# A change to a kernel

A Trainium2 kernel in raw Bass for eight cores. Each change is traced through the code before it is run; then its result is given, and at the end why.

## The inputs

From the reference program:

~~~python
kernel_name = 'mk_hybrid_d2_jaxref_r8_1127d9'
~~~

The reference program's inputs, by name, type and shape, before any split over the cores:

~~~text
L0_attn_a_resid_pre: float32 [8, 256, 256]
L0_attn_a_Wq: float32 [2048, 256]
L0_attn_a_Wk: float32 [2048, 256]
L0_attn_a_Wv: float32 [2048, 256]
L0_attn_a_Wo: float32 [256, 2048]
L0_attn_b_attn_norm_w: float32 [256]
L0_attn_b_Wq: float32 [256, 256]
L0_attn_b_Wk: float32 [256, 256]
L0_attn_b_Wv: float32 [256, 256]
L0_attn_b_Wg: float32 [256, 256]
L0_attn_b_Wo: float32 [256, 256]
L0_attn_b_conv_wq: float32 [256, 4]
L0_attn_b_conv_wk: float32 [256, 4]
L0_attn_b_conv_wv: float32 [256, 4]
L0_attn_b_gnorm_w: float32 [32]
L0_attn_b_mlp_norm_w: float32 [256]
L0_attn_b_W_gate: float32 [256, 704]
L0_attn_b_W_down: float32 [352, 256]
L0_ffn_router_w: float32 [16, 256]
L0_ffn_w_gate: float32 [16, 256, 176]
L0_ffn_w_up: float32 [16, 256, 176]
L0_ffn_w_down: float32 [16, 176, 256]
L0_ffn_sh_gate: float32 [256, 704]
L0_ffn_sh_up: float32 [256, 704]
L0_ffn_sh_down: float32 [704, 256]
L0_ffn_sh_gate_w: float32 [256, 1]
L1_attn_a_Wq: float32 [2048, 256]
L1_attn_a_Wk: float32 [2048, 256]
L1_attn_a_Wv: float32 [2048, 256]
L1_attn_a_Wg: float32 [2048, 256]
L1_attn_a_Wo: float32 [256, 2048]
L1_attn_a_Ws1: float32 [16, 256]
L1_attn_a_Ws2: float32 [1024, 16]
L1_attn_a_bs2: float32 [1024]
L1_attn_a_g_norm_weight: float32 [128]
L1_attn_b_norm_w: float32 [256]
L1_attn_b_select_proj_w: float32 [256, 256]
L1_attn_b_select_proj_b: float32 [256]
L1_attn_b_select_gate: float32 [256]
L1_attn_b_x_proj_w: float32 [384, 256]
L1_attn_b_dt_proj_w: float32 [256, 128]
L1_attn_b_dt_proj_b: float32 [256]
L1_attn_b_A_log: float32 [256, 128]
L1_attn_b_D_param: float32 [256]
L1_attn_b_out_proj_w: float32 [256, 256]
L1_ffn_gate_w: float32 [8, 256]
L1_ffn_w1: float32 [8, 176, 256]
L1_ffn_w2: float32 [8, 256, 176]
L1_ffn_w3: float32 [8, 176, 256]
L1_ffn_sw1: float32 [352, 256]
L1_ffn_sw2: float32 [256, 352]
L1_ffn_sw3: float32 [352, 256]
~~~

## The kernel

This version passes the check below. Parts that the changes do not touch are left out, as marked.

~~~python
from contextlib import ExitStack
import numpy as np
import concourse.bass as bass
from concourse import mybir
F32 = mybir.dt.float32
BF16 = mybir.dt.bfloat16
F32R = mybir.dt.float32r
ALU = mybir.AluOpType
ACT = mybir.ActivationFunctionType
AX = mybir.AxisListType.X
P = 128
CORES = 8
S, D = 256, 256
KC = D // P
# ... lines 15 to 17 left out
class Chain:
    def __init__(self, eng, sem):
        self.eng, self.sem, self.k = eng, sem, 0
# ... lines 21 to 23 left out
    def wait(self, carrier=None):
        self.eng.wait_ge(self.sem, self.k)
        if carrier is not None:
            self.eng.memset(carrier, 0.0)
# ... lines 28 to 36 left out
class Loads:
# ... lines 38 to 61 left out
    def start(self, eng):
        for view, src, arrived in self.first:
            eng.dma_start(view, src).then_inc(arrived, 16)
class Shared:
    def __init__(self, nc, ctx, dram):
        self.nc, self.ctx, self.dram = nc, ctx, dram
        sb = lambda name, shape, dt=F32: ctx.enter_context(nc.sbuf_tensor(name, shape, dt))
        self.x = sb("x", [P, CT, D])
        self.xn = sb("xn", [P, CT, D])
        self.xT = sb("xT", [P, KC, S])
# ... lines 72 to 101 left out
    def wait_normed(self, eng):
        eng.wait_ge(self.normed, CT * self.norms)
def dve_layer_norm(nc, sh, dve, chain, x, x_taken, root_eps=None):
# ... lines 105 to 107 left out
    chain.wait(carrier=sh.scratch[:, :])
# ... lines 109 to 128 left out
def pe_residual(nc, sh, out):
    nc.tensor.matmul(out, sh.ident[:, :], sh.x[:, :, :], start=True, stop=False, skip_group_check=True)
# ... lines 131 to 135 left out
        last = nc.scalar.activation(x, out, ACT.Copy)
    last.then_inc(sh.x_taken, 1)
    sh.takes += 1
def pool_rstd(nc, sh, pool, roots=1):
# ... lines 140 to 142 left out
def pe_three(nc, bank, highs, lows, start, stop, **kw):
    nc.tensor.matmul(bank, highs[0], highs[1], start=start, stop=False, **kw)
    nc.tensor.matmul(bank, highs[0], lows[1], start=False, stop=False, **kw)
    return nc.tensor.matmul(bank, lows[0], highs[1], start=False, stop=stop, **kw)
def pool_low(nc, value, high, low):
    return nc.gpsimd.tensor_tensor(low, value, high.bitcast(F32), ALU.subtract)
def pe_features(nc, src, ident, banks, done):
    for kc in range(KC):
# ... lines 151 to 153 left out
def pe_normed_features(nc, sh, pe, banks, done, root=False):
# ... lines 155 to 157 left out
        for kc in range(KC):
# ... lines 159 to 161 left out
def pe_stay_busy(nc, sh, bank, products):
    source = sh.ident[:, :].rearrange("p (a t) -> p a t", a=1).broadcast_to([P, 4, P])
    for _ in range(products):
        nc.tensor.matmul(bank.rearrange(BANK4[len(bank.shape)], t=P), sh.ident[:, :], source, start=True, stop=True,
                         skip_group_check=True)
# ... lines 167 to 169 left out
    sh.ident_ready = sh.sem("ld_ident")
# ... lines 171 to 194 left out
def l0_attention_loads(sh):
    d, loads = sh.dram, Loads(sh.block_inputs)
    loads.keys, loads.keys_in = loads.constant(d["a0_keys"], [P, CAUSAL])
    loads.w, loads.w_in = loads.ring(d["a0_w"], A0_HEADS, A0_RING, 4 * D)
    return loads
def l0_attention_block(nc, sh, loads, following):
# ... lines 201 to 205 left out
    RING = A0_RING
    SPLIT = 6
    SLOPES = [2.0 ** (-8.0 * (h + 1) / H) for h in range(H)]
    s = lambda name: sh.sem(f"a0_{name}")
    w_in, keys = loads.w_in, loads.keys
# ... lines 211 to 216 left out
    with ExitStack() as ctx:
        sb = lambda name, shape, dt=F32: ctx.enter_context(nc.sbuf_tensor(f"a0_{name}", shape, dt))
        ps = lambda name, shape: ctx.enter_context(nc.psum_tensor(f"a0_{name}", shape, F32))
        w = loads.w.rearrange("p r (a m) -> p r a m", a=4)
        w_h, w_l = (sb(f"w_{n}", [P, SPLIT, 4, D], F32R) for n in "hl")
# ... lines 222 to 235 left out
        def _(sp):
            sh.wait_normed(sp)
            sh.clear_old(sp)
            for h in range(RING, H):
                sp.wait_ge(qk_low, h - RING + 1)
                sp.wait_ge(vo_low, h - RING + 1)
                sp.dma_start(loads.w[:, h % RING, :], d["a0_w"][h]).then_inc(w_in[h][0], 16)
            following.start(sp)
        @block.tensor
        def _(pe):
            def project_qk(h):
# ... lines 247 to 250 left out
                for a in range(2):
                    for kc in range(KC):
                        last = pe_three(nc, qkb[h % 2][:, a, :], (part(w_h, a, kc), x_h[:, kc, :]),
                                        (part(w_l, a, kc), x_l[:, kc, :]), kc == 0, kc == KC - 1)
                last.then_inc(qk_done, 1)
            def project_v(pair, j):
# ... lines 257 to 261 left out
                for kc in range(KC):
                    tokens = slice(j * P, (j + 1) * P)
                    last = pe_three(nc, vb[pair % 2][:, j, :].rearrange("p (a e) -> p a e", a=2),
                                    (x_h[:, kc, tokens], both(w_h, kc)), (x_l[:, kc, tokens], both(w_l, kc)),
                                    kc == 0, kc == KC - 1, skip_group_check=True)
                last.then_inc(v_done, 1)
            def scores(h):
# ... lines 269 to 272 left out
                for half, (c0, c1) in enumerate(QCOLS):
                    last = nc.tensor.matmul(score[h % 2][:, c0:c1], q[:, h % 2, half * P:(half + 1) * P],
                                            k[:, h % 2, 0:(half + 1) * P], start=True, stop=True, skip_group_check=True)
# ... lines 276 to 282 left out
            def values(h):
# ... lines 284 to 287 left out
                nc.tensor.matmul(zb[:, 0, :], v[:, h // 2 % 2, 0, h % 2, :], probsT[:, h % 2, 0:S], start=True, stop=False,
                                 skip_group_check=True)
                nc.tensor.matmul(zb[:, 0, P:S], v[:, h // 2 % 2, 1, h % 2, :], probsT[:, h % 2, S:CAUSAL], start=False, stop=True,
                                 skip_group_check=True).then_inc(z_done, 1)
            def output(h):
                pe.wait_ge(z_ready, h + 1)
                pe.wait_ge(vo_low, h + 1)
                for j in range(CT):
                    tokens = slice(j * P, (j + 1) * P)
                    last = pe_three(nc, out[:, j, :], (z_h[:, h % 2, tokens], w_h[:, h % SPLIT, 3, :]),
                                    (z_l[:, h % 2, tokens], w_l[:, h % SPLIT, 3, :]),
                                    False, h == H - 1, skip_group_check=True)
# ... lines 300 to 327 left out
        def _(act):
            def high_qk(h):
                act.wait_ge(*w_in[h])
                if h >= SPLIT:
                    act.wait_ge(qk_done, h - SPLIT + 1)
                nc.scalar.activation(w_h[:, h % SPLIT, 0:2, :], w[:, h % RING, 0:2, :], ACT.Copy).then_inc(qk_high, 1)
            def high_vo(h):
                if h >= SPLIT:
                    act.wait_ge(wo_done, h - SPLIT + 1)
                nc.scalar.activation(w_h[:, h % SPLIT, 2:4, :], w[:, h % RING, 2:4, :], ACT.Copy).then_inc(vo_high, 1)
# ... lines 338 to 386 left out
        def _(pool):
            def low_qk(h):
                pool.wait_ge(qk_high, h + 1)
                pool_low(nc, w[:, h % RING, 0:2, :], w_h[:, h % SPLIT, 0:2, :], w_l[:, h % SPLIT, 0:2, :]).then_inc(qk_low, 1)
# ... lines 391 to 409 left out
        def _(dve):
            chain = sh.chain
            def low_vo(h):
                dve.wait_ge(vo_high, h + 1)
                nc.vector.tensor_tensor(w_l[:, h % SPLIT, 2:4, :], w[:, h % RING, 2:4, :],
                                        w_h[:, h % SPLIT, 2:4, :].bitcast(F32), ALU.subtract).then_inc(vo_low, 1)
# ... lines 416 to 472 left out
def ffn_loads(sh, weights, router, sel, experts, n_tiles, shared, gated):
    loads = Loads(sh.ffn_inputs)
    loads.router, loads.router_in = loads.constant(router, [P, KC, experts + gated])
    loads.w, loads.w_in = loads.ring(weights, n_tiles, FFN_RING, 2 * KC * P + D)
    loads.onehot, loads.onehot_in = loads.constant(sel, [P, (n_tiles - shared) * P], BF16)
    return loads
def ffn_block(nc, sh, loads, following, table_next, root_eps, tag, weights, experts, top, n_tiles, shared, gated):
    E, T, SHARED = experts, n_tiles, shared
    R = E + gated
# ... lines 482 to 487 stand in the diff
    w, w_in, rt, onehot = loads.w, loads.w_in, loads.router, loads.onehot
    xT_banked, xT_even, xT_odd, x_high, x_low = s("xT_banked"), s("xT_even"), s("xT_odd"), s("x_high"), s("x_low")
    logits_done, shifted, exps_done, parts_ready = s("logits"), s("shifted"), s("exps"), s("parts")
    shares_banked, shares_ready, shared_added = s("shares_banked"), s("shares"), s("shared_added")
    w_high, w_low, half_done = s("w_high"), s("w_low"), s("half_done")
    gu_done, silu_done, act_done, bcast_done = s("gu_done"), s("silu_done"), s("act_done"), s("bcast_done")
    hidden_done, hidden_high, hidden_low = s("hidden_done"), s("hidden_high"), s("hidden_low")
    down_done, init, x_final = s("down_done"), s("init"), s("x_final")
    with ExitStack() as ctx:
        sb = lambda name, shape, dt=F32: ctx.enter_context(nc.sbuf_tensor(f"{tag}_{name}", shape, dt))
        ps = lambda name, shape, dt=F32: ctx.enter_context(nc.psum_tensor(f"{tag}_{name}", shape, dt))
        GU = 2 * KC * P
        w_h, w_l = sb("w_h", [P, SPLITS, GU + D], F32R), sb("w_l", [P, SPLITS, GU + D], F32R)
# ... lines 501 to 506 stand in the diff
        parts = sb("parts", [P, CT, P], BF16)
        shares = sb("shares", [P, S], BF16)
        gu = [ps(f"gu{i}", [P, 2, S]) for i in range(BANKS)]
        bcast = [ps(f"bcast{i}", [P, 2 * S]) for i in range(2)]
        out = [ps(f"out{j}", [P, D]) for j in range(CT)]
        routed = lambda i, n: bcast[1][:, 64 * i:64 * i + CT * n].rearrange("p (j r) -> p j r", j=CT)
        logits, exps, rest, share, left = routed(0, R), routed(1, R), routed(2, E + pad), routed(3, E), routed(4, E)
        total = bcast[1][:, 64 * 5:64 * 5 + CT]
        turned = bcast[0][:, 0:S // 2].bitcast(BF16)
# ... lines 516 to 524 stand in the diff
        def _(sp):
# ... lines 526 to 532 stand in the diff
                rows = sh.dram["out"].rearrange("(j p) d -> p j d", p=P)
                for j in range(CT):
                    sp.wait_ge(x_final, j + 1)
                    sp.dma_start(rows[:, j, :], sh.x[:, j, :]).then_inc(sh.out_done, 16)
        @block.tensor
# ... lines 538 to 568 stand in the diff
            pe_normed_features(nc, sh, pe, (gu[0][:, 0, :], gu[1][:, 0, :]), xT_banked)
            if not gated:
                for j in range(CT):
                    nc.tensor.matmul(out[j][:, :], sh.ident[:, :], sh.x[:, j, :], start=True, stop=False, skip_group_check=True)
            pe.wait_ge(xT_even, 1)
            pe.wait_ge(xT_odd, 1)
            pe.wait_ge(*loads.router_in)
            for j in range(CT):
                for kc in range(KC):
                    last = nc.tensor.matmul(logits[:, j, :], sh.xT[:, kc, j * P:(j + 1) * P], rt[:, kc, :],
                                            start=kc == 0, stop=kc == KC - 1, skip_group_check=True)
            last.then_inc(logits_done, 1)
            pe.wait_ge(x_low, KC)
            for t in range(AHEAD):
                gate_up(t)
            for t in range(T):
                if t + AHEAD < T:
                    gate_up(t + AHEAD)
                if t == SHARED - 1:
                    pe.wait_ge(shares_ready, 1)
                    pe.wait_ge(*loads.onehot_in)
                    broadcast(SHARED)
                    broadcast(SHARED + 1)
                if t >= SHARED and t + 2 < T:
                    broadcast(t + 2)
                project(t)
                if t == SHARED - 2:
# ... lines 596 to 599 left out
            pe_stay_busy(nc, sh, bcast[(T - SHARED) % 2][:, :], 3 if following.first else 0)
        @block.scalar
        def _(act):
            def high(t):
                act.wait_ge(*w_in[t])
                if t >= SPLITS:
                    act.wait_ge(down_done, t - SPLITS + 1)
                nc.scalar.activation(w_h[:, t % SPLITS, :], w[:, t % RING, :], ACT.Copy).then_inc(w_high, 1)
            def silu(t):
                act.wait_ge(gu_done, t + 1)
                if t >= BANKS:
                    act.wait_ge(hidden_done, t - BANKS + 1)
                nc.scalar.activation(act_g[:, t % BANKS, :], gu[t % BANKS][:, 0, :], ACT.Silu).then_inc(silu_done, 1)
            def high_hidden(t):
                act.wait_ge(hidden_done, t + 1)
                if t >= HIDDEN:
# ... lines 616 to 642 stand in the diff
                if t + AHEAD < T:
                    silu(t + AHEAD)
            if table_next:
                act_first_table(nc, sh)
            if following.first and not gated:
                act_finish(nc, sh, act, [(sh.x[:, j, :], out[j][:, :]) for j in range(CT)])
        @block.gpsimd
        def _(pool):
            nc.gpsimd.memset(parts[:, :, :], 0.0).then_inc(init, 1)
# ... lines 652 to 661 stand in the diff
        def _(dve):
            chain = sh.chain
            link = chain.link
            def wide(v, n):
                return v.rearrange("p (j a) -> p j a", a=1).broadcast_to([P, CT, n])
# ... lines 667 to 673 stand in the diff
                                            ALU.mult).then_inc(act_done, 1)
# ... lines 675 to 684 stand in the diff
                link(nc.vector.tensor_reduce(total[:, :], exps[:, :, 0:E], AX, ALU.add))
                link(nc.vector.reciprocal(inv[:, :], total[:, :]))
                link(nc.vector.tensor_tensor(probs[:, :, 0:E], exps[:, :, 0:E], wide(inv[:, :], E), ALU.mult),
                     carrier=sh.scratch[:, :])
                for j in range(CT):
                    chain.mark(nc.vector.max(best[:, j, :], probs[:, j, :]))
# ... lines 691 to 712 left out
            nc.vector.tensor_copy(sh.xT[:, 1, :], gu[1][:, 0, :]).then_inc(xT_odd, 1)
            for kc in range(KC):
                dve.wait_ge(x_high, kc + 1)
                nc.vector.tensor_tensor(x_l[:, kc, :], gu[kc][:, 0, :], x_h[:, kc, :].bitcast(F32), ALU.subtract).then_inc(x_low, 1)
# ... lines 717 to 719 left out
                link(nc.vector.tensor_scalar(logit[:, :, E], logits[:, :, E], -1.0, None, ALU.mult))
            nc.vector.tensor_tensor(logit[:, :, 0:E], logits[:, :, 0:E], wide(top1[:, :], E), ALU.subtract).then_inc(shifted, 1)
            dve.wait_ge(init, 2)
            dve.wait_ge(exps_done, 1)
            best_of()
# ... lines 725 to 736 stand in the diff
                if gated and t == SHARED - 1:
                    dve.wait_ge(down_done, SHARED)
                    for j in range(CT):
                        nc.vector.scalar_tensor_tensor(out=sh.x[:, j, :], in0=out[j][:, :], scalar=gate[:, j:j + 1],
                                                       in1=sh.x[:, j, :], op0=ALU.mult, op1=ALU.add).then_inc(shared_added, 1)
                if t + AHEAD < T:
                    activate(t + AHEAD)
                if t == SHARED - 2:
                    dve.wait_ge(shares_banked, 1)
                    nc.vector.tensor_copy(shares[:, :], turned).then_inc(shares_ready, 1)
                    weigh(SHARED)
            banked = ((half_done, 1), (down_done, T))
# ... lines 749 to 767 left out
def retention_loads(sh):
    d, loads = sh.dram, Loads(sh.block_inputs)
    c = loads.constant
    loads.cols, loads.cols_in = c(d["rt_cols"], [P, KC, 3 * RT_TAPS + 3])
# ... lines 772 to 779 left out
def retention_block(nc, sh, loads, following):
    H, DK, TAPS, EPS, MT = RT_HEADS, D // RT_HEADS, RT_TAPS, 1e-5, RT_MT
# ... lines 782 to 787 left out
    w_high, w_low = s("w_high"), s("w_low")
# ... lines 789 to 796 left out
    gate_done, act_ready, hidden_ready, down_done = s("gate_done"), s("act_ready"), s("hidden_ready"), s("down_done")
    with ExitStack() as ctx:
        sb = lambda name, shape, dt=F32: ctx.enter_context(nc.sbuf_tensor(f"rt_{name}", shape, dt))
        ps = lambda name: ctx.enter_context(nc.psum_tensor(f"rt_{name}", [P, 2, 2 * S], F32))
        wqkvg, wo, w_gate, w_down = loads.wqkvg, loads.wo, loads.w_gate, loads.w_down
        swap, rope, decay, cols = loads.swap, loads.rope, loads.decay, loads.cols
# ... lines 803 to 806 left out
        w_h, w_l = (sb(f"w_{n}", [P, 3, KC, D], F32R) for n in "hl")
# ... lines 808 to 821 left out
        act_g = sb("act_g", [P, MT, S])
# ... lines 823 to 825 left out
        both = lambda bank: bank[:, :, 0:S]
# ... lines 827 to 835 left out
        def _(pe):
# ... lines 837 to 840 left out
            for a, bank in enumerate((Bk, C, E)):
                pe.wait_ge(w_low, a + 1)
                for m in range(KC):
                    for kc in range(KC):
                        cols_m = slice(m * P, (m + 1) * P)
                        last = pe_three(nc, bank[:, m, 0:S], (w_h[:, a, kc, cols_m], x_h[:, kc, :]),
                                        (w_l[:, a, kc, cols_m], x_l[:, kc, :]), kc == 0, kc == KC - 1)
# ... lines 848 to 852 left out
            def convolve_v(j):
                pe.wait_ge(raw_ready, 3)
                for m in range(KC):
                    for i in range(TAPS):
                        last = nc.tensor.matmul(E[:, j, m * P:(m + 1) * P], raw[:, 2, m, j * P + i:(j + 1) * P + i],
                                                taps[:, m, i, :], start=i == 0, stop=i == TAPS - 1, skip_group_check=True)
# ... lines 859 to 863 left out
            def scores(m):
# ... lines 865 to 867 left out
                for kb in range(CT):
                    for i in range(HT):
                        rows = slice(DK * i, DK * (i + 1))
                        last = nc.tensor.matmul(score[i][:, kb * S:kb * S + S - kb * P], turned[rows, 1, m, kb * P:(kb + 1) * P],
                                                turned[rows, 0, m, kb * P:S], start=True, stop=True, skip_group_check=True)
                        if kb == CT - 1:
                            last.then_inc(a_done, 1)
            def values(m):
                pe.wait_ge(a_ready, HT * (m + 1))
                for kb in range(CT):
                    for i in range(HT):
                        h = HT * m + i
                        last = nc.tensor.matmul(E[DK * i:DK * (i + 1), m, kb * P:S], v[:, kb, h * DK:(h + 1) * DK],
                                                ad[:, i, (0, S)[kb]:(S, CAUSAL)[kb]], start=kb == 0, stop=kb == CT - 1,
                                                skip_group_check=True)
# ... lines 883 to 894 left out
            for j in range(CT):
                for kc in range(KC):
                    last = nc.tensor.matmul(A[:, j, 0:D], sh.xT[:, kc, j * P:(j + 1) * P], wqkvg[:, 3, kc, :],
# ... lines 898 to 915 left out
            for kc in range(KC):
                pe.wait_ge(turned_ready, kc + 1)
                for j in range(CT):
                    last = nc.tensor.matmul(A[:, j, 0:D], featT[:, kc, j * P:(j + 1) * P], wo_scaled[:, kc, :],
                                            start=kc == 0, stop=kc == KC - 1, skip_group_check=True)
# ... lines 921 to 935 left out
            for j in range(CT):
                nc.tensor.matmul(E[:, j, 0:D], sh.ident[:, :], sh.x[:, j, :], start=True, stop=False, skip_group_check=True)
                nc.tensor.matmul(E[:, j, 0:D], sh.ident[:, :], hh[:, j, :], start=False, stop=False, skip_group_check=True)
            for t in range(MT):
                pe.wait_ge(hidden_ready, t + 1)
                for j in range(CT):
                    last = nc.tensor.matmul(E[:, j, 0:D], act_g[:, t, j * P:(j + 1) * P], w_down[:, t, :],
                                            start=False, stop=t == MT - 1, skip_group_check=True)
            last.then_inc(down_done, 1)
            pe_stay_busy(nc, sh, A[:, 0, :], 3)
        @block.scalar
        def _(act):
# ... lines 948 to 952 left out
            for a in range(3):
                nc.scalar.activation(w_h[:, a, :, :], wqkvg[:, a, :, :], ACT.Copy).then_inc(w_high, 1)
            act.wait_ge(*loads.cols_in)
            act.wait_ge(init, 1)
            for kc in range(KC):
                act.wait_ge(xT_banked, kc + 1)
                nc.scalar.activation(x_h[:, kc, :], A[:, kc, 0:S], ACT.Copy, scale=cols[:, kc, 12:13]).then_inc(x_high, 1)
            for kc in range(KC):
                act.wait_ge(x_low, kc + 1)
                last = nc.scalar.activation(sh.xT[:, kc, :], A[:, kc, 0:S], ACT.Copy, scale=cols[:, kc, 12:13])
# ... lines 963 to 987 left out
            for kc in range(KC):
                last = nc.scalar.activation(featT[:, kc, :], Bk[:, kc, 0:S], ACT.Copy, scale=cols[:, kc, 13:14])
            last.then_inc(turned_ready, 1)
            for t, bank in enumerate((A, Bk, C)):
                act.wait_ge(gate_done, t + 1)
                nc.scalar.activation(act_g[:, t, :], bank[:, 0, 0:S], ACT.Silu).then_inc(act_ready, 1)
# ... lines 994 to 996 left out
        def _(pool):
# ... lines 998 to 1002 left out
            for a in range(3):
                pool.wait_ge(w_high, a + 1)
                pool_low(nc, wqkvg[:, a, :, :], w_h[:, a, :, :], w_l[:, a, :, :]).then_inc(w_low, 1)
            pool.wait_ge(*loads.cols_in)
            for m in range(KC):
                for i in range(TAPS):
                    last = nc.gpsimd.tensor_scalar(taps[:, m, i, :], sh.ident[:, :], cols[:, m, 2 * TAPS + i:2 * TAPS + i + 1],
# ... lines 1010 to 1012 left out
            for kc in range(KC):
                last = nc.gpsimd.tensor_scalar(wo_scaled[:, kc, :], wo[:, kc, :], cols[:, kc, 14:15], 1.0, ALU.mult, ALU.mult)
# ... lines 1015 to 1026 left out
        def _(dve):
# ... lines 1028 to 1036 left out
            for kc in range(KC):
                dve.wait_ge(x_high, kc + 1)
                nc.vector.scalar_tensor_tensor(out=x_l[:, kc, :], in0=A[:, kc, 0:S], scalar=cols[:, kc, 12:13],
                                               in1=x_h[:, kc, :].bitcast(F32), op0=ALU.mult,
                                               op1=ALU.subtract).then_inc(x_low, 1)
            for a in range(2):
                dve.wait_ge(raw_ready, a + 1)
                for i in range(TAPS):
                    for m in range(KC):
                        tap = cols[:, m, a * TAPS + i:a * TAPS + i + 1]
# ... lines 1047 to 1094 left out
            for t, bank in enumerate((A, Bk, C)):
                dve.wait_ge(act_ready, t + 1)
                nc.vector.tensor_tensor(act_g[:, t, :], act_g[:, t, :], bank[:, 1, 0:S], ALU.mult).then_inc(hidden_ready, 1)
            dve.wait_ge(down_done, 1)
            dve_layer_norm(nc, sh, dve, chain, both(E), True)
A1_HEADS, A1_RING, A1_SLOTS, A1_LOW = 16, 6, 64, 16
def l1_attention_loads(sh):
# ... lines 1102 to 1105 left out
    loads.w, loads.w_in = loads.ring(d["a1_w"], A1_HEADS, A1_RING, 5 * D)
# ... lines 1107 to 1109 left out
def l1_attention_block(nc, sh, loads, following):
# ... lines 1111 to 1113 left out
    RA = R + 1
    RING = A1_RING
    SPLIT = 3
    WV, WO, W_END = 2 * D, 4 * D, 5 * D
# ... lines 1118 to 1120 left out
    w_in = loads.w_in
    xT_banked, x_high, xT_ready, x_low = s("xT_banked"), s("x_high"), s("xT_ready"), s("x_low")
    w_high, w_low = s("w_high"), s("w_low")
# ... lines 1124 to 1137 left out
    with ExitStack() as ctx:
        sb = lambda name, shape, dt=F32: ctx.enter_context(nc.sbuf_tensor(f"a1_{name}", shape, dt))
        ps = lambda name: ctx.enter_context(nc.psum_tensor(f"a1_{name}_bank", [P, 2 * S], F32))
        w, ws1, ws2, rope, masks, gn = loads.w, loads.ws1, loads.ws2, loads.rope, loads.masks, loads.gn
        w_h, w_l = (sb(f"w_{n}", [P, SPLIT, WO], F32R) for n in "hl")
# ... lines 1143 to 1146 left out
        low = sb("low", [RA, S])
# ... lines 1148 to 1176 left out
        def _(sp):
            sh.wait_normed(sp)
            sh.clear_old(sp)
            for h in range(RING, H):
                sp.wait_ge(wo_low, h - RING + 1)
                sp.dma_start(w[:, h % RING, :], d["a1_w"][h]).then_inc(w_in[h][0], 16)
            following.start(sp)
        @block.tensor
        def _(pe):
            def project_qk(h):
                pe.wait_ge(w_low, 2 * h + 1)
                if h:
                    pe.wait_ge(qk_swapped, h)
                for a_ in range(2):
                    for kc in range(KC):
                        cols = slice(a_ * D + kc * P, a_ * D + (kc + 1) * P)
                        last = pe_three(nc, pair[:, a_, :], (w_h[:, h % SPLIT, cols], x_h[:, kc, :]),
                                        (w_l[:, h % SPLIT, cols], x_l[:, kc, :]), kc == 0, kc == KC - 1)
                last.then_inc(qk_done, 1)
            def project_vg(h, j):
                pe.wait_ge(w_low, 2 * h + 2)
# ... lines 1198 to 1201 left out
                for kc in range(KC):
                    last = pe_three(nc, vg[:, j, :, :], (x_h[:, kc, tokens], both(w_h, kc)),
                                    (x_l[:, kc, tokens], both(w_l, kc)), kc == 0, kc == KC - 1,
                                    skip_group_check=True)
                if j == CT - 1:
                    last.then_inc(vg_done, 1)
            def slots(group, t):
                if group:
                    pe.wait_ge(ok_read, t + 1)
                for j in range(CT):
                    last = nc.tensor.matmul(slotb[:, j, :], low[:, j * P:(j + 1) * P],
                                            ws2[:, group * GROUP * M:(group + 1) * GROUP * M],
                                            start=True, stop=True, skip_group_check=True)
                last.then_inc(slot_done, 1)
            def slot_sums(h):
# ... lines 1217 to 1221 left out
                nc.tensor.matmul(sumb, masks[:, 1, 0:P], es(h), start=True, stop=False, skip_group_check=True)
                nc.tensor.matmul(sumb[:, 1, :], ones[:, :], es(h)[:, 0, :], start=False, stop=True,
                                 skip_group_check=True).then_inc(sum_done, 1)
# ... lines 1225 to 1228 left out
            def causal_products(bank, keys, queries):
                for kb in range(CT):
                    last = nc.tensor.matmul(bank[:, kb * S:kb * S + S - kb * P], keys[:, kb * P:(kb + 1) * P],
                                            queries[:, kb * P:S], start=True, stop=True, skip_group_check=True)
# ... lines 1233 to 1241 left out
            def ok_products(h):
# ... lines 1243 to 1245 left out
                for half in range(CT):
                    for kb in range(half + 1):
                        last = nc.tensor.matmul(okb[:, half, :], key_block(a, half, kb), es(h)[:, kb, :],
                                                start=kb == 0, stop=kb == half, skip_group_check=True)
# ... lines 1250 to 1260 left out
            def o_products(h):
# ... lines 1262 to 1265 left out
                for half in range(CT):
                    for kb in range(half + 1):
                        last = nc.tensor.matmul(o_bank[:, half * DH:(half + 1) * DH], key_block(w2, half, kb),
                                                v[:, h % 2, kb, :], start=kb == 0, stop=kb == half, skip_group_check=True)
# ... lines 1270 to 1277 left out
            def output(h):
                pe.wait_ge(oT_ready, h + 1)
                pe.wait_ge(wo_low, h + 1)
                for j in range(CT):
                    tokens = slice(j * P, (j + 1) * P)
                    last = pe_three(nc, out[:, j, :], (oT_h[:, tokens], wo_h[:, h % SPLIT, :]),
                                    (oT_l[:, tokens], wo_l[:, h % SPLIT, :]),
                                    False, h == H - 1, skip_group_check=True)
# ... lines 1286 to 1292 left out
            for kc in range(KC):
                last = nc.tensor.matmul(o_bank[0:R, 0:S], ws1[:, kc, :], sh.xT[:, kc, :], start=kc == 0, stop=kc == KC - 1)
# ... lines 1295 to 1339 left out
        def _(act):
# ... lines 1341 to 1362 left out
            def high(h, part):
                cols = slice(part * WV, (part + 1) * WV)
                act.wait_ge(*w_in[h])
                if h >= SPLIT:
                    act.wait_ge(vg_done, h - SPLIT + 1)
                nc.scalar.activation(w_h[:, h % SPLIT, cols], w[:, h % RING, cols], ACT.Copy).then_inc(w_high, 1)
# ... lines 1369 to 1387 left out
            def high_wo(h):
                if h >= SPLIT:
                    act.wait_ge(wo_done, h - SPLIT + 1)
                nc.scalar.activation(wo_h[:, h % SPLIT, :], w[:, h % RING, WO:W_END], ACT.Copy).then_inc(wo_high, 1)
            act.wait_ge(sh.var_ready, sh.norms)
            high(0, 0)
# ... lines 1394 to 1396 left out
            for kc, bank in enumerate((qk_bank, vg_bank)):
                act.wait_ge(x_low, kc + 1)
                nc.scalar.activation(sh.xT[:, kc, :], bank[:, 0:S], ACT.Copy).then_inc(xT_ready, 1)
            high(0, 1)
            high(1, 0)
            act.wait_ge(init, 3)
            act.wait_ge(low_done, 1)
            nc.scalar.activation(low[0:R, :], o_bank[0:R, 0:S], ACT.Copy).then_inc(low_ready, 1)
            swap_qk(0)
            high(1, 1)
            high(2, 0)
            high(2, 1)
# ... lines 1409 to 1413 left out
            for t in range(H + 2):
# ... lines 1415 to 1418 left out
                if t + 3 < H:
                    high(t + 3, 0)
                    high(t + 3, 1)
# ... lines 1422 to 1439 left out
        def _(pool):
            nc.gpsimd.memset(low[:, :], 1.0).then_inc(init, 1)
# ... lines 1442 to 1452 left out
            def low_w(h, part):
                cols = slice(part * WV, (part + 1) * WV)
                pool.wait_ge(w_high, 2 * h + part + 1)
                pool_low(nc, w[:, h % RING, cols], w_h[:, h % SPLIT, cols], w_l[:, h % SPLIT, cols]).then_inc(w_low, 1)
            def low_wo(h):
                pool.wait_ge(wo_high, h + 1)
                pool_low(nc, w[:, h % RING, WO:W_END], wo_h[:, h % SPLIT, :], wo_l[:, h % SPLIT, :]).then_inc(wo_low, 1)
# ... lines 1460 to 1580 left out
def ssm_loads(sh):
    d, loads = sh.dram, Loads(sh.block_inputs)
    c = loads.constant
    loads.cols, loads.cols_in = c(d["ss_cols"], [P, KC, 5])
# ... lines 1585 to 1592 left out
def ssm_block(nc, sh, loads, following):
# ... lines 1594 to 1596 left out
    DEEP, SLOTS, BANKS, CROWS = 4, 2, 2, 6
# ... lines 1598 to 1600 left out
    products = lambda k: sum(j <= k for j in direct)
# ... lines 1602 to 1621 left out
    with ExitStack() as ctx:
        sb = lambda name, shape, dt=F32: ctx.enter_context(nc.sbuf_tensor(f"ss_{name}", shape, dt))
        ps = lambda name: ctx.enter_context(nc.psum_tensor(f"ss_{name}", [P, 2, S], F32))
        w_sel, w_delta, w_bc, w_dt, w_out = loads.w_sel, loads.w_delta, loads.w_bc, loads.w_dt, loads.w_out
        onehot, cols, a_log = loads.onehot, loads.cols, loads.a_log
# ... lines 1627 to 1630 left out
        z, e, w1, low, dt, u = (sb(n, [P, KC, S]) for n in ("z", "e", "w1", "low", "dt", "u"))
# ... lines 1632 to 1640 left out
        b_rows, spare, y = [ps(f"b_rows{i}") for i in range(BANKS)], ps("spare"), ps("y")
# ... lines 1642 to 1663 left out
        def _(pe):
# ... lines 1665 to 1668 left out
            for m in range(KC):
                for kc in range(KC):
                    last = nc.tensor.matmul(selected[:, m, :], w_sel[:, kc, m * P:(m + 1) * P], sh.xT[:, kc, :],
                                            start=kc == 0, stop=kc == KC - 1, skip_group_check=True)
            last.then_inc(select_done, 1)
            pe_stay_busy(nc, sh, spare[:, :, :], 2)
            def project_rows(unit):
                bank, bc, g0 = UNITS[unit]
                for g in range(2):
                    for kc in range(KC):
                        last = nc.tensor.matmul(bank[0:ROWS, g, :], w_bc[:, kc, bc * G + g0 + g, :], xg[:, kc, :],
                                                start=kc == 0, stop=kc == KC - 1, skip_group_check=True)
# ... lines 1681 to 1688 left out
            for m in range(KC):
                last = nc.tensor.matmul(step[:, m, :], w_dt[:, m * P:(m + 1) * P], delta[:, :], start=True, stop=True,
                                        skip_group_check=True)
# ... lines 1692 to 1698 left out
            for half in range(CT):
                for kc in range(KC):
                    last = nc.tensor.matmul(b_turned[:, half, :].rearrange("p (g r) -> p g r", g=G),
                                            xg[:, kc, half * P:(half + 1) * P], w_bc[:, kc, 0:G, 0:RN],
                                            start=kc == 0, stop=kc == KC - 1, skip_group_check=True)
# ... lines 1704 to 1725 left out
            def spread_b(n):
# ... lines 1727 to 1730 left out
                if n >= BANKS:
                    pe.wait_ge(dbu_ready, n - BANKS + 1)
                for i in range(2):
                    g, r = divmod(2 * k + i, RN)
                    last = nc.tensor.matmul(b_rows[n % BANKS][:, i, :], onehot[:, r, :], packed[:, g, :],
                                            start=True, stop=True, skip_group_check=True)
                last.then_inc(b_spread, 1)
            def add(k):
# ... lines 1739 to 1741 left out
                for i in range(2):
                    if k == PAIRS - 1:
                        pe.wait_ge(last_hc, i + 1)
                    for m in range(KC):
                        last = nc.tensor.matmul(y[:, m, :], sh.ident[:, :], hc[:, k % DEEP, i, m, :],
                                                start=k == 0 and i == 0 and m == 0, stop=k == PAIRS - 1 and i == 1,
                                                skip_group_check=True)
# ... lines 1749 to 1751 left out
            for k in range(PAIRS):
                if k + 1 in direct:
                    spread_b(direct.index(k + 1))
# ... lines 1755 to 1761 left out
            for j in range(CT):
                nc.tensor.matmul(b_rows[j][:, 0, :], sh.ident[:, :], sh.x[:, j, :], start=True, stop=False, skip_group_check=True)
            add(PAIRS - 1)
            pe.wait_ge(*loads.w_out_in)
            for kc in range(KC):
                pe.wait_ge(y_ready, kc + 1)
                for j in range(CT):
                    last = nc.tensor.matmul(b_rows[j][:, 0, :], yT[:, kc, j * P:(j + 1) * P], w_out[:, kc, :],
                                            start=False, stop=kc == KC - 1, skip_group_check=True)
# ... lines 1771 to 1774 left out
        def _(act):
# ... lines 1776 to 1780 left out
            for kc in range(KC):
                last = nc.scalar.activation(sh.xT[:, kc, :], x_turned[:, kc, 0, :], ACT.Copy, scale=cols[:, kc, 0:1])
            last.then_inc(xT_ready, 1)
            act.wait_ge(select_done, 1)
            for m in range(KC):
                last = nc.scalar.activation(mask[:, m, :], selected[:, m, :], ACT.Sigmoid, scale=cols[:, m, 2:3],
# ... lines 1787 to 1791 left out
            def high(b):
                bank, _, g0 = UNITS[2 * b]
                act.wait_ge(bc_done, 2 * b + 1)
                nc.scalar.activation(packed[:, g0:g0 + 2, :], bank[0:ROWS, :, :], ACT.Copy).then_inc(high_ready, 1)
# ... lines 1796 to 1810 left out
            high(0)
            act.wait_ge(dt_sum, 1)
            nc.scalar.activation(flat(low[:, :, :]), flat(w1[:, :, :]), ACT.Ln).then_inc(dt_ln, 1)
# ... lines 1814 to 1843 left out
            for k in range(PAIRS):
# ... lines 1845 to 1852 left out
                if k == 0:
                    high(1)
# ... lines 1855 to 1873 left out
        def _(dve):
# ... lines 1875 to 1877 left out
            nc.vector.tensor_tensor(gated_bias[:, :], cols[:, :, 1], cols[:, :, 2], ALU.mult).then_inc(bias_ready, 1)
# ... lines 1879 to 1884 left out
            nc.vector.tensor_tensor(flat(xg[:, :, :]), flat(mask[:, :, :]), flat(sh.xT[:, :, :]), ALU.mult).then_inc(xg_ready, 1)
# ... lines 1886 to 1897 left out
            for m in range(KC):
                nc.vector.tensor_scalar(z[:, m, :], step[:, m, :], cols[:, m, 3:4], None, ALU.add).then_inc(dt_in, 1)
# ... lines 1900 to 2042 left out
def pack_ffn(gates, ups, downs):
    def whole(a, axis):
        short = -a.shape[axis] % P
        return np.pad(a, [(0, short if ax == axis else 0) for ax in range(2)])
# ... lines 2047 to 2076 left out
        sh = Shared(nc, ctx, d)
# ... lines 2078 to 2112 left out
~~~

## The check

Each version is built for the chip and then run in the instruction-level simulator with its race detector on. The run must end, and the outputs must be finite and agree with the reference within bounds. A version can fail by a data race, a semaphore race, a deadlock, NaN or inf, wrong values, a read of memory that it has not written, or a refusal by the build. The simulator fills memory that was never written with NaN and refuses most reads of bytes that still belong to an earlier tile.

## Change 1, to the kernel above

~~~diff
--- before.py
+++ after.py
@@ -482,6 +482,7 @@
     AHEAD = 4
     BANKS, RING, SPLITS = 4, FFN_RING, 7
     HIDDEN = 4
+    WHOLE_IN, WHOLE_HIDDEN = (0,), (0, T - 2, T - 1)
     pad = max(8 - top, 4)
     assert 3 * E <= P
     s = lambda name: sh.sem(f"{tag}_{name}")
@@ -501,6 +502,7 @@
         x_h, x_l = sb("x_h", [P, KC, S], F32R), sb("x_l", [P, KC, S], F32R)
         act_g = sb("act_g", [P, BANKS, S])
         hidden_h, hidden_l = sb("hidden_h", [P, HIDDEN, S], F32R), sb("hidden_l", [P, HIDDEN, S], F32R)
+        hidden_w = sb("hidden_w", [P, len(WHOLE_HIDDEN), S])
         logit = sb("logit", [P, CT, R])
         top1, inv, gate = sb("top1", [P, CT]), sb("inv", [P, CT]), sb("gate", [P, CT])
         probs, best = sb("probs", [P, CT, E + pad]), sb("best", [P, CT, 8])
@@ -516,9 +518,20 @@
         def hidden(t):
             return gu[t % BANKS][:, 1, :] if t < SHARED else bcast[(t - SHARED) % 2][:, 0:S]
         block = sh.block
+        def whole(t):
+            return hidden_w[:, WHOLE_HIDDEN.index(t), :]
+        def split_weights(t):
+            return t + 1 - sum(u <= t for u in WHOLE_IN)
+        def split_hiddens(t):
+            return t + 1 - sum(u <= t for u in WHOLE_HIDDEN)
+        def wait_hidden(eng, t):
+            if t in WHOLE_HIDDEN:
+                eng.wait_ge(hidden_done, t + 1)
+            else:
+                eng.wait_ge(hidden_low, split_hiddens(t))
         def wait_freed(eng, t):
             if t < SHARED:
-                eng.wait_ge(hidden_low, t + 1)
+                wait_hidden(eng, t)
             else:
                 eng.wait_ge(act_done, t - SHARED + 1)
         @block.sync
@@ -526,7 +539,10 @@
             sh.wait_normed(sp)
             sh.clear_old(sp)
             for t in range(RING, T):
-                sp.wait_ge(w_low, t - RING + 1)
+                if t - RING in WHOLE_IN:
+                    sp.wait_ge(down_done, t - RING + 1)
+                else:
+                    sp.wait_ge(w_low, split_weights(t - RING))
                 sp.dma_start(w[:, t % RING, :], weights[t]).then_inc(w_in[t][0], 16)
             following.start(sp)
             if not following.first:
@@ -538,31 +554,42 @@
         def _(pe):
             def gate_up(t):
                 i, slot = t % BANKS, t % SPLITS
-                pe.wait_ge(w_low, t + 1)
+                if t in WHOLE_IN:
+                    pe.wait_ge(*w_in[t])
+                else:
+                    pe.wait_ge(w_low, split_weights(t))
                 if t >= BANKS:
                     wait_freed(pe, t - BANKS)
                 for a in range(2):
                     for kc in range(KC):
                         cols = slice((a * KC + kc) * P, (a * KC + kc + 1) * P)
+                        if t in WHOLE_IN:
+                            last = nc.tensor.matmul(gu[i][:, a, :], w[:, t % RING, cols], sh.xT[:, kc, :],
+                                                    start=kc == 0, stop=kc == KC - 1)
+                            continue
                         last = pe_three(nc, gu[i][:, a, :], (w_h[:, slot, cols], x_h[:, kc, :]),
                                         (w_l[:, slot, cols], x_l[:, kc, :]), kc == 0, kc == KC - 1)
                 last.then_inc(gu_done, 1)
             def broadcast(t):
                 k = t - SHARED
                 if k >= 2:
-                    pe.wait_ge(hidden_low, t - 1)
+                    wait_hidden(pe, t - 2)
                 nc.tensor.matmul(bcast[k % 2][:, 0:S], onehot[:, k * P:(k + 1) * P], shares[:, :],
                                  start=True, stop=True).then_inc(bcast_done, 1)
             def project(t):
-                pe.wait_ge(hidden_low, t + 1)
+                wait_hidden(pe, t)
                 if gated and t == SHARED:
                     pe.wait_ge(shared_added, CT)
                 starts, ends = (0, SHARED) if gated else (), (SHARED - 1, T - 1) if gated else (T - 1,)
                 for j in range(CT):
                     cols = slice(j * P, (j + 1) * P)
-                    last = pe_three(nc, out[j][:, :], (hidden_h[:, t % HIDDEN, cols], w_h[:, t % SPLITS, GU:GU + D]),
-                                    (hidden_l[:, t % HIDDEN, cols], w_l[:, t % SPLITS, GU:GU + D]),
-                                    t in starts, t in ends, skip_group_check=True)
+                    if t in WHOLE_HIDDEN:
+                        last = nc.tensor.matmul(out[j][:, :], whole(t)[:, cols], w[:, t % RING, GU:GU + D],
+                                                start=t in starts, stop=t in ends, skip_group_check=True)
+                    else:
+                        last = pe_three(nc, out[j][:, :], (hidden_h[:, t % HIDDEN, cols], w_h[:, t % SPLITS, GU:GU + D]),
+                                        (hidden_l[:, t % HIDDEN, cols], w_l[:, t % SPLITS, GU:GU + D]),
+                                        t in starts, t in ends, skip_group_check=True)
                     if t == T - 1 and j == 0:
                         last.then_inc(half_done, 1)
                 last.then_inc(down_done, 1)
@@ -616,27 +643,25 @@
                     act.wait_ge(down_done, t - HIDDEN + 1)
                 nc.scalar.activation(hidden_h[:, t % HIDDEN, :], hidden(t), ACT.Copy).then_inc(hidden_high, 1)
             act.wait_ge(sh.var_ready, sh.norms)
-            high(0)
+            high(1)
             act.wait_ge(xT_banked, 1)
             nc.scalar.activation(sh.xT[:, 0, :], gu[0][:, 0, :], ACT.Copy).then_inc(xT_even, 1)
             nc.scalar.activation(x_h[:, 0, :], gu[0][:, 0, :], ACT.Copy).then_inc(x_high, 1)
             act.wait_ge(xT_odd, 1)
             nc.scalar.activation(x_h[:, 1, :], gu[1][:, 0, :], ACT.Copy).then_inc(x_high, 1)
-            high(1)
             high(2)
+            high(3)
             act.wait_ge(shifted, 1)
             nc.scalar.activation(exps[:, :, :], logit[:, :, :], ACT.Exp).then_inc(exps_done, 1)
-            high(3)
             high(4)
             silu(0)
             high(5)
             silu(1)
-            high_hidden(0)
             silu(2)
             high_hidden(1)
             silu(3)
             for t in range(T):
-                if t and t + 1 < T:
+                if t and t + 1 < T and t + 1 not in WHOLE_HIDDEN:
                     high_hidden(t + 1)
                 if t + 6 < T:
                     high(t + 6)
@@ -652,10 +677,11 @@
             nc.gpsimd.memset(probs[:, :, :], -1.0).then_inc(init, 1)
             def low(t):
                 slot = t % SPLITS
-                pool.wait_ge(w_high, t + 1)
+                pool.wait_ge(w_high, split_weights(t))
                 pool_low(nc, w[:, t % RING, :], w_h[:, slot, :], w_l[:, slot, :]).then_inc(w_low, 1)
             for t in range(T):
-                low(t)
+                if t not in WHOLE_IN:
+                    low(t)
             if following.first:
                 pool_rstd(nc, sh, pool, 1 if root_eps is None else 2)
         @block.vector
@@ -667,7 +693,7 @@
             def activate(t):
                 dve.wait_ge(silu_done, t + 1)
                 if t < SHARED:
-                    nc.vector.tensor_tensor(hidden(t), act_g[:, t % BANKS, :], gu[t % BANKS][:, 1, :],
+                    nc.vector.tensor_tensor(whole(t) if t in WHOLE_HIDDEN else hidden(t), act_g[:, t % BANKS, :], gu[t % BANKS][:, 1, :],
                                             ALU.mult).then_inc(hidden_done, 1)
                 else:
                     nc.vector.tensor_tensor(act_g[:, t % BANKS, :], act_g[:, t % BANKS, :], gu[t % BANKS][:, 1, :],
@@ -675,10 +701,10 @@
             def weigh(t):
                 dve.wait_ge(bcast_done, t - SHARED + 1)
                 dve.wait_ge(act_done, t - SHARED + 1)
-                nc.vector.tensor_tensor(hidden(t), act_g[:, t % BANKS, :], bcast[(t - SHARED) % 2][:, 0:S],
+                nc.vector.tensor_tensor(whole(t) if t in WHOLE_HIDDEN else hidden(t), act_g[:, t % BANKS, :], bcast[(t - SHARED) % 2][:, 0:S],
                                         ALU.mult).then_inc(hidden_done, 1)
             def low_hidden(t):
-                dve.wait_ge(hidden_high, t + 1)
+                dve.wait_ge(hidden_high, split_hiddens(t))
                 nc.vector.tensor_tensor(hidden_l[:, t % HIDDEN, :], hidden(t), hidden_h[:, t % HIDDEN, :].bitcast(F32),
                                         ALU.subtract).then_inc(hidden_low, 1)
             def best_of():
@@ -725,12 +751,11 @@
             activate(0)
             take_share()
             activate(1)
-            low_hidden(0)
             activate(2)
             split_share()
             activate(3)
             for t in range(T):
-                if t + 1 < T:
+                if t + 1 < T and t + 1 not in WHOLE_HIDDEN:
                     low_hidden(t + 1)
                 if t >= SHARED - 1 and t + 2 < T:
                     weigh(t + 2)
~~~

### Trace

1. Hunks in order.
 - Constants: `WHOLE_IN = (0,)`, `WHOLE_HIDDEN = (0, T-2, T-1)`.
 - SBUF: new fp32 `hidden_w [P, 3, S]`.
 - Helpers: `whole`, `split_weights`, `split_hiddens`, `wait_hidden`; `wait_freed` uses the last.
 - SP: the reload of tile 0's ring slot waits `down_done` rather than `w_low`.
 - PE: `gate_up(0)` multiplies raw `w` by `sh.xT`; `broadcast` and `project` wait through `wait_hidden`; `project` of tiles 0, T-2, T-1 reads `hidden_w` and raw `w`.
 - ACT: `high(0)` and `high_hidden` of the three tiles are gone, with highs reordered.
 - Pool: `low(0)` is gone and its wait renumbered.
 - DVE: `activate` and `weigh` write `hidden_w` for whole tiles; their `low_hidden` is gone.

2. `hidden_w` adds 3 x 256 x 4 = 3072 bytes per partition. The full SBUF total cannot be formed, because the `Shared` and other allocations are left out. It is drawn from the block's own `ctx`.

3. Are the weight counts consistent? ACT now calls `high(1)`, `high(2)`, `high(3)`, `high(4)`, `high(5)`, then `high(t + 6)` from tile 6, so tile t brings `w_high` to t. `split_weights(t)` is t+1-1 = t for t >= 1, so Pool's `low(1)` waits 1, `low(2)` waits 2, and `low(T-1)` waits T-1. `w_low` follows the same numbers; `gate_up(1)` waits 1 and `gate_up(T-1)` waits T-1. Every tile from 1 is covered exactly once.

4. Are the hidden counts consistent? `high_hidden(1)` runs in the prologue, then the loop gives 2 through T-3, since T-2 and T-1 are excluded. `hidden_high` reaches t after tile t, and `split_hiddens(t)` = t for 1 <= t <= T-3. `low_hidden(1)` runs at loop trip t = 0 and waits 1; `low_hidden(T-3)` at trip T-4 waits T-3. `project(1)` waits `hidden_low` 1, and `project(T-3)` waits T-3. Tiles 0, T-2 and T-1 wait `hidden_done` 1, T-1 and T. `hidden_done` still increments once for every tile, in DVE order: `activate` below SHARED, then `weigh`. The counts agree.

5. Who writes what `gate_up(0)` reads? `sh.xT[:, 0, :]` comes from ACT with `xT_even`, and `sh.xT[:, 1, :]` from DVE with `xT_odd`. PE has already passed `pe.wait_ge(xT_even, 1)` and `pe.wait_ge(xT_odd, 1)` for the router. Raw `w` slot 0 is covered by `pe.wait_ge(*w_in[t])`. The target `gu[0]` still held the features; `pe.wait_ge(x_low, KC)` comes before, and `x_low` follows the ACT and DVE reads of both banks. The operands are both fp32 with 256 moving columns, and each `gu[i]` is 2 x 256 x 4 = 2048 bytes, one bank. `continue` comes after `last` is assigned, so `gu_done` attaches to a real matmul.

6. Can the slot of tile 0 be overwritten too early? SP's first ring trip is t = RING: `sp.wait_ge(down_done, t - RING + 1)` is 1, met by the last matmul of `project(0)`. PE completes matmuls in program order, as the Trainium skill states, so `gate_up(0)` and both halves of `project(0)` have read. The next trip waits `w_low` >= split_weights(1) = 1, the low of tile 1, which follows its high. Raw `w` of T-2 and T-1 is read late by `project`; those slots would only be refilled by tiles beyond T-1, which do not exist for a ring of two or more. Their arrival reaches PE through `w_in`, `w_high` and `w_low` in `gate_up`.

7. Can the new wait on `down_done` close a cycle? The load of tile RING waits for `project(0)`, which follows `gate_up(0)` to `gate_up(4)` on PE. `gate_up(4)` needs tile 4 loaded, so a ring of 4 would lock and a ring of 5 or more would not: with 5, `high(5)` stalls ACT, but `high(4)` and `silu(0)` stand before it, and `project(0)` needs only `hidden_done` 1 from `activate(0)`. With 6, the stalled call is `high(6)` in trip 0, after all the prologue silus. The value of `FFN_RING` is left out; no printed line shows it to be 4. PE's share waits stand at `t == SHARED - 1` and come after trip 0, because DVE makes `shares_ready` at trip SHARED-2, so SHARED is at least 2.

8. Is `gu[0]` freed correctly? `gate_up(4)` calls `wait_freed(0)`, giving `hidden_done` >= 1. `activate(0)` waits `silu_done` 1, so ACT's read of half 0 is finished, and its own read of half 1 ends with the increment. No `high_hidden(0)` or `low_hidden(0)` reads that bank any more. For tile 1, `hidden_low` >= 1 covers ACT and DVE.

9. Are the `bcast` banks freed correctly? `broadcast(t)` with k >= 2 waits for tile t-2; the last is T-1, waiting for T-3, a split tile with `hidden_low` T-3. DVE produces this at trip T-4, while PE asks at its trip T-3. `weigh(T-1)` on DVE trip T-3 waits `bcast_done`, issued by PE before `project(T-3)`; no circle. At the end `pe_stay_busy` writes `bcast[(T - SHARED) % 2]`, the bank of tile T-2, after `project(T-1)` waited `hidden_done` T, by which `weigh(T-2)` had read it.

10. Is `hidden_w` safe? Three distinct slots, each written once per block by DVE, which has one PSUM input in `activate` and `weigh` and now an SBUF output: legal. PE reads after `hidden_done`. `act_g` reuse still goes through `hidden_done` in `silu`.

11. Does `out` accumulate correctly? In the gated form `project(0)` starts with `start=True` in each `out[j]`; otherwise the residual identity product started it. Later products add; `stop` falls on tile T-1. `half_done` still follows j = 0 and `down_done` j = 1. Exact fp32 products replace the split sum of three, so values stay close.

12. Can the next loads or clears hit late readers? In the next block SP calls `sh.wait_normed`, which needs CT norms, behind `down_done` T in the `banked` pair; PE's raw reads of `w` are finished by then. The `hidden_done` waits of PE are earlier too. `w_h` slot 0 goes first to tile 7, after `down_done` 1, with no earlier user.

13. The counts, the frees and the operands all close on printed lines. The riskiest new access is PE's late read of raw `w` slot 0, held by `sp.wait_ge(down_done, t - RING + 1)`. What remains open is the unseen ring length and the unformed SBUF total. The forecast is a pass.

Verdict before the run: it passes the check (chance of passing: 80 in 100).

### Result

The version passed the check. It also gave the right result on a Trainium2 chip.

## Why change 1 passed

A near version failed with a data race:

~~~text
PsumBankConflict: PSUM bank conflict (core 0): PE WRITE(f01_gu0) and the earlier Activation READ(f01_gu0) both use PSUM bank 0, partitions 0-31, and nothing orders them: the earlier instruction is Activation instruction #112 and engine PE is only synchronized with Activation instructions through #111.
Prior Instruction I-2231 : ACT Activation out=[dt.float32r@f01_x_h_set:[[512, 128], [1, 256]]] in=[dt.float32@f01_gu0_set:[[512, 128], [1, 256]], 0, 1, 0] func=ActivationFunctionType.Copy  update:S[f01_x_high]++1
[cut]
~~~

From that version to this one:

~~~diff
--- before.py
+++ after.py
@@ -606,7 +606,6 @@
                                             start=kc == 0, stop=kc == KC - 1, skip_group_check=True)
             last.then_inc(logits_done, 1)
-            gate_up(0)
             pe.wait_ge(x_low, KC)
-            for t in range(1, AHEAD):
+            for t in range(AHEAD):
                 gate_up(t)
             for t in range(T):
~~~

The riskiest place is `gate_up(0)`. It now needs neither `x_h`, `x_l` nor a split weight, only raw `w` and `sh.xT`, yet its first matmul overwrites `gu[0][:, 0, :]`, the bank that still holds the turned features. After `xT_even`, that bank is still read by ACT's copy into `x_h[:, 0, :]` and by DVE's subtraction into `x_l[:, 0, :]`. The line that keeps it right is `pe.wait_ge(x_low, KC)`, which here stands before the whole `for t in range(AHEAD)` loop. Each `x_low` increment follows `dve.wait_ge(x_high, kc + 1)`, so a count of KC implies that both engines have left both feature banks.

In the near version `gate_up(0)` stood above that wait. Of the waits on ACT and DVE after the features were banked, PE had then only `xT_even` and `xT_odd` behind it. The message names exactly this pair: PE's write of `f01_gu0` against ACT's `Copy` from `f01_gu0` into `f01_x_h`, which updates `f01_x_high`, with PE synchronised only through ACT instruction #111, the one before it. Moving `gate_up(0)` below the wait is the whole difference. The rule is the skill page's: two engines must not access one PSUM bank and quadrant at once, so guard by bank. The chip run of the passing version was correct; no chip run of the near version is shown.

The trace in hindsight. The forecast was right. Step 5 decided it: it named `gu[0]` still holding the features and closed it with `pe.wait_ge(x_low, KC)`, which the near version shows to be the necessary line. The recounts of steps 3 and 4 hold: `w_high` and `w_low` reach t after tile t, and `hidden_low` reaches T-3. Step 11 is wrong for the gated form where it says that later products add and that `stop` falls on tile T-1: `starts` also holds SHARED and `ends` also holds SHARED - 1, so `project(SHARED)` overwrites `out` after `shared_added`. The change leaves that line as it was, so the forecast does not suffer. Step 13 put the greatest risk in the late read of raw `w`, while the near version failed at `gu[0]`. Step 7 rested on the left-out value of `FFN_RING`, and step 2 on left-out allocations; the pass settles both, since the build found space and the run ended. Step 12 leans on the `banked` line, whose use is left out.

To carry over. When a matmul group is switched to operands that are ready earlier, check that the waits it no longer needs for data were not also what kept it out of a PSUM bank that other engines still read; here `x_low` has to stay in front of the first write to `gu[0]`.
